# Edge-attention graph network layer over heterogeneous nodes with running softmax sums

A Trainium2 kernel in raw Bass, and a series of changes to it. Each change is traced through the code, then its result is given.

The kernel builds a table of projected node features and scores, then walks 400000 edges as 125 chunks of 25 tiles, five chunks per loop trip, with one program per engine. For each chunk the tensor engine picks destination scores into `ps_pick` with one-hot matmuls, forms messages in `ps_msg`, counts destinations in `ps_signs`, and selects some source rows of the next chunk into `ps_sel`; gathers fill the other rows of `gath`. The vector engine reduces the picks, takes the selected rows through `sel_prod`, computes attention arguments against the running maximum `mrun`, and scans weighted messages into `sums`. The scalar engine does the exponentials and signs and stores the rows. Semaphores such as `pick_mm`, `sel_mm`, `sel_read` and `msg_used` order the engines, while `dve_step`, through `done`, `step` and `need`, orders the vector engine against itself.

## The inputs

The reference program's inputs, by name, type and shape:

~~~text
x: float32 [12500, 32]
src: int32 [400000]
dst: int32 [400000]
edge_attr_16: float32 [400000, 16]
edge_type_8: int32 [400000]
node_type_4: int32 [12500]
L0_gnn_hetero_w: float32 [4, 32, 32]
L0_gnn_hetero_b: float32 [4, 32]
L0_gnn_edge_type_emb: float32 [8, 16]
L0_gnn_edge_attr_w: float32 [16, 16]
L0_gnn_att_w: float32 [96, 1]
L0_gnn_lin_w: float32 [48, 32]
~~~

## The kernel

This version passes the check below. Parts that the changes do not touch are left out, as marked.

~~~python
import concourse.bass as bass
from concourse import mybir
from contextlib import ExitStack
N_NODES = 12500
N_EDGES = 400000
F_IN = 32
F_EDGE = 16
N_NODE_TYPES = 4
N_EDGE_TYPES = 8
SLOPE = 0.2
P = 128
EPP = N_EDGES // P
NPP = -(-N_NODES // P)
N_PAD = P * NPP
T = 25
CHUNKS = EPP // T
U = 5
ITERS = CHUNKS // U
TURN = T // 5
AHEAD = 2
BLOCK = 5
BPC = T // BLOCK
N_BLOCKS = N_EDGES // BLOCK
NO_ROWS = 10
DIGITS = (98, 4, 4, 8, 8)
DIGIT_AT = (0, 98, 102, 106, 114)
KD = sum(DIGITS)
LO = 128
PICK_T = 4
PICKS = -(-T // PICK_T)
SIGNS_AFTER = PICKS - 2
PART_AT = (0, 12, 24, T)
TS = (2, 2, 2, 2, 2)
TS_BEFORE = (0, 2, 4, 6, 8)
TS_ITER = sum(TS)
TSM = max(TS)
SEL = CHUNKS * TSM
G = 5
TG = T // G
YW = F_IN + 2
NG = 7
GN = NPP // NG
VW = F_IN + 1
RW = F_IN + 3
HALF = VW - F_IN // 2
META = 2 * T + 1
BIG = 3.0e38
OUT_OF = -float(2 ** 126)
ROUND = 12582912.0
N7 = 7
NODE_ITERS = NPP // N7
WARM_UP = 14
MB = N7 * N_NODE_TYPES
def gnn_kernel(nc, x, meta, dst_rows, dst_tmajor, type_tmajor, sel_src, row_edges, row_last, edge_attr_t, node_type,
               hetero_wT, hetero_bT, edge_type_emb, edge_attr_w, att_w, lin_w, out):
    fp32, bf16, i32 = mybir.dt.float32, mybir.dt.bfloat16, mybir.dt.int32
    ALU, ACT, AX = mybir.AluOpType, mybir.ActivationFunctionType, mybir.AxisListType
    ds = bass.ds
    table_dram = nc.dram_tensor("table_dram", (N_PAD, YW), fp32, kind="Internal").ap()
    digit_dram = nc.dram_tensor("digit_dram", (len(DIGITS), CHUNKS, T * P), bf16, kind="Internal").ap()
    score_dram = nc.dram_tensor("score_dram", (N_PAD,), fp32, kind="Internal").ap()
    sel_code_dram = nc.dram_tensor("sel_code_dram", (CHUNKS, TSM * P), mybir.dt.float16, kind="Internal").ap()
    rows_dram = nc.dram_tensor("rows_dram", (N_EDGES + N_PAD * BLOCK, RW), fp32, kind="Internal").ap()
# ... lines 64 to 68 left out
    with ctx:
        def sb(name, shape, dt=fp32):
            return ctx.enter_context(nc.sbuf_tensor(name, shape, dt))
        def sem(name):
            return ctx.enter_context(nc.semaphore(name))
# ... lines 74 to 101 left out
        table = node_buf[:, 0:NPP * YW].rearrange("p (n f) -> p n f", f=YW)
        def in_node_buf(at, shape, parts=P):
            size = shape[0] * shape[1]
            return node_buf[0:parts, at:at + size].rearrange("p (a b) -> p a b", b=shape[1])
# ... lines 106 to 109 left out
        hm = [sb(f"hm{k}", [P, N7, P]) for k in range(2)]
        hmask = [sb(f"hmask{k}", [P, MB]) for k in range(2)]
        hmT = [sb(f"hmT{k}", [P, N7 * P]) for k in range(2)]
        maskT = [sb(f"maskT{k}", [MB, P]) for k in range(2)]
        s_node = sb("s_node", [P, NPP])
        s_full = sb("s_full", [P, LO])
        s_dst = sb("s_dst", [P, LO])
        lo_digit = [sb(f"lo_digit{k}", [P, LO]) for k in range(3)]
        out_of = sb("out_of", [P, LO])
        row_base = sb("row_base", [P, 6])
        row_code = sb("row_code", [P, 1])
        digit_pen = sb("digit_pen", [P, 3])
        type_col = sb("type_col", [P, 1])
# ... lines 123 to 125 left out
        dst_i = hi_f[:].bitcast(i32)
        meta_sb = [sb(f"meta{u}", [P, META], i32) for u in range(U)]
        attr_sb = [sb(f"attr{u}", [G * F_EDGE, TG * P]) for u in range(U)]
        hib_sb = [sb(f"hib{u}", [P, T * P], bf16) for u in range(U)]
        gath = [sb(f"gath{u}", [P, T, YW]) for u in range(U)]
        rows = [sb(f"rows{u}", [P, T, RW]) for u in range(U)]
        onehot = sb("onehot", [P, -(-EPP // 2)])
        onehot_last = sb("onehot_last", [P, (T - PART_AT[2]) * P])
        digit_i = node_buf[:, 0:EPP].bitcast(i32)
        digit_b = [onehot[:].bitcast(bf16)[:, 0:EPP], *(b[:, 0:EPP] for b in hib_sb[1:])]
        type_i = h[:].rearrange("p n f -> p (n f)")[:, 0:EPP].bitcast(i32)
        eae_s = in_node_buf(0, [2, TG * P // 2], G * F_EDGE)
        eae = in_node_buf(TG * P, [2, TG * P // 2], G * F_EDGE)
        dstc = [sb(f"dstc{u}", [P, T + 1]) for u in range(U)]
        hic = [sb(f"hic{u}", [P, BPC]) for u in range(U)]
        loc = [sb(f"loc{u}", [P, BPC]) for u in range(U)]
        sign_hi = hi_f[:, 0:BPC * P // 2].bitcast(bf16).rearrange("p (t m) -> p t m", m=P)
        sign_lo = hi_f[:, BPC * P // 2:BPC * (P + NPP) // 2].bitcast(bf16).rearrange("p (t m) -> p t m", m=NPP)
        pen = sb("pen", [P, T])
        dscore = sb("dscore", [P, T])
        alpha = sb("alpha", [P, T])
        mrun = sb("mrun", [P, T + 1])
        args = sb("args", [P, 2, T])
        wts = sb("wts", [P, 2, T])
        keep = sb("keep", [P, VW, T + 1])
        sums = sb("sums", [P, VW, T + 1])
        sel_code = sb("sel_code", [P, SEL], mybir.dt.float16)
        sel_node = sb("sel_node", [P, SEL])
        code_sb = [dst_f[:, (NG + u) * (TSM * P // 2):(NG + u + 1) * (TSM * P // 2)].bitcast(mybir.dt.float16)
                   for u in range(U)]
        sel_onehot = dst_f[:, 0:NG * TSM * P // 2].bitcast(bf16).rearrange("p (g e) -> p g e", g=NG)
        onehot_parts = [onehot[:, 0:PART_AT[1] * P], dst_f[:, NG * TSM * P // 2 + U * TSM * P // 2:][:, 0:PART_AT[1] * P], onehot_last[:]]
        sel_mask = sb("sel_mask", [P, TSM, GN])
        sel_prod = h[:].rearrange("p n f -> p (n f)")[:, T * NPP:T * NPP + VW * GN].rearrange("p (f n) -> p f n", n=GN)
        table_group = [table[:, g * GN:(g + 1) * GN, 0:VW].rearrange("p n f -> p f n") for g in range(NG)]
        part_rest = [b[:].rearrange("p a b -> p (a b)")[:, 0:VW * GN].rearrange("p (f n) -> p f n", n=GN)
                     for b in (*rows, *hm)]
        def part_of(k, g):
            return parts[:, k, g, :].rearrange("p (f n) -> p f n", n=GN)
# ... lines 165 to 201 left out
        def bank(name, n=1):
            return ctx.enter_context(nc.psum_tensor(name, [P, n, 512], fp32))
        ps_attr = bank("ps_attr", 2)
        ps_msg = bank("ps_msg", 2)
        ps_pick = bank("ps_pick", 2)
        ps_misc = bank("ps_misc", 2)
        ps_sel = ps_misc[:, 0, 0:VW * GN]
        terms = ps_misc[:, 1, 0:HALF * (T + 1)].rearrange("p (f t) -> p f t", t=T + 1)
        halves = ((0, F_IN // 2), (F_IN // 2, VW))
        ps_signs = ps_pick[:, 1, 0:NPP]
        msg_parts = [(ps_msg[:, b, 0:n * VW].rearrange("p (t f) -> p t f", f=VW), slice(3 * G * b, 3 * G * b + n))
                     for b, n in enumerate((3 * G, 2 * G))]
        ps_hmT = [ps_attr, ps_pick]
        weights_in = sem("weights_in")
        zeroed = sem("zeroed")
# ... lines 217 to 315 left out
        def count(n):
            return n + 1
        def selected(i, u):
            return i * TS_ITER + TS_BEFORE[u]
        def start_at_one(eng, *sems):
            for s in sems:
                eng.sem_inc(s, 1)
        def is_unsorted(eng):
            eng.wait_ge(unsorted_ready, 1)
            return eng.value_load(unsorted_i[0:1, 0:1], min_val=0, max_val=1)
        block = ctx.enter_context(nc.Block())
        @block.sync
        def _(sp):
            def load_hib(c, u):
                for k, (n, at) in enumerate(zip(DIGITS, DIGIT_AT)):
                    sp.dma_start(hib_sb[u][at:at + n, :], digit_dram[k, ds(c, 1), :].rearrange("a e -> (a e)")
                                 .partition_broadcast(n)).then_inc(hib_in[u], 16)
            def load_code(c, u):
                sp.dma_start(code_sb[u], sel_code_dram[ds(c, 1), :].rearrange("a e -> (a e)")
                             .partition_broadcast(P)).then_inc(code_in[u], 16)
            def load_attr(c, u):
                sp.dma_start(attr_sb[u][:], edge_attr_t[:, ds(c, 1), :].rearrange("k a m -> k (a m)")).then_inc(
                    attr_in[u], 16)
# ... lines 339 to 364 left out
            sp.dma_start(type_i, type_tmajor).then_inc(type_in, 16)
            sp.dma_start(dst_f[:].bitcast(i32), dst_rows).then_inc(dst_in, 16)
            sp.wait_ge(s_node_out, 16)
            sp.dma_start(s_full[0:DIGITS[0], :], score_dram.rearrange("(p n) -> p n", n=LO)).then_inc(s_full_in, 16)
            for k in range(len(DIGITS)):
                sp.wait_ge(digit_ready, k + 1)
                sp.dma_start(digit_dram[k].rearrange("c (a b) -> (c a b)", a=1).rearrange("(p e) -> p e", p=P),
                             digit_b[k]).then_inc(digits_out, 16)
            sp.dma_start(sel_tmp[0].bitcast(i32), sel_src).then_inc(sel_in, 16)
            sp.wait_ge(digits_out, 16 * len(DIGITS))
# ... lines 375 to 383 left out
            with sp.Fori(1, ITERS) as i:
                for u in range(U):
                    sp.wait_ge(sums_ready, count(i * U + u + 1 - U))
                    sp.dma_start(meta_sb[u][:], meta[:, ds(i * U + u, 1), :].rearrange("p a m -> p (a m)")).then_inc(
                        meta_in[u], 16)
# ... lines 389 to 393 left out
            flag = is_unsorted(sp)
            sp.wait_ge(sel_mm, count(ITERS * TS_ITER))
            sp.dma_start(x_sb, x).then_inc(x_in, 16)
            with sp.If(flag < 1):
                sp.dma_start(tails[:], rows_pm[:, EPP - 1, :]).then_inc(tails_in, 16)
                sp.wait_ge(tails_in, 16)
            with sp.If(flag >= 1):
# ... lines 401 to 414 left out
        def _(pool):
# ... lines 416 to 421 left out
            for tile, base, step, mult in ((part, 0, 0, 1), (free98, 0, 1, 0), (free128, 0, 1, 0),
# ... lines 423 to 425 left out
                nc.gpsimd.iota(tile[:], [[step, tile.shape[1]]], base=base, channel_multiplier=mult,
                               allow_small_or_imprecise_dtypes=True).then_inc(consts, 1)
            for k, pattern in enumerate(([[1, 4], [0, 32]], [[0, 4], [1, 4], [0, 8]], [[0, 16], [1, 8]])):
                nc.gpsimd.iota(lo_digit[k][:], pattern, base=0, channel_multiplier=0,
                               allow_small_or_imprecise_dtypes=True).then_inc(consts, 1)
            pool.wait_ge(table_out, 16)
            pool.wait_ge(node_rows_out, 16)
# ... lines 433 to 486 left out
        def _(act):
# ... lines 488 to 493 left out
            nc.scalar.copy(node_w[:], ps_misc[:, 0, 0:YW])
            nc.scalar.copy(node_b[:], ps_misc[0:MB, 0, YW:2 * YW]).then_inc(node_w_sb, 1)
            act.wait_ge(var_ready, 1)
            nc.scalar.sqrt(stat[:, 3, :], stat[:, 2, :]).then_inc(dev_ready, 1)
# ... lines 498 to 511 left out
            for g in range(NG):
                act.wait_ge(rest_ready, NG + g + 1)
                last = nc.scalar.copy(part_of(2, g), part_rest[g])
            last.then_inc(parts_ready, 1)
# ... lines 516 to 518 left out
            def scale_attr(c):
                act.wait_ge(attr_mm, c + 1)
                act.wait_ge(eae_ready, count(c))
                nc.scalar.mul(eae_s, ps_attr[0:G * F_EDGE, :, 0:TG * P // 2], SLOPE).then_inc(eae_scaled, 1)
            def chunk(i, u, final):
                c = i * U + u
                act.wait_ge(places_ready, c + 1)
                act.wait_ge(signs_mm, count(c))
                for t in range(BPC):
                    nc.scalar.activation(sign_hi[:, t, :], half128[:], ACT.Sign, bias=hic[u][:, t:t + 1],
                                         scale=-1.0)
                    last = nc.scalar.activation(sign_lo[:, t, :], half128[:, 0:NPP], ACT.Sign,
                                                bias=loc[u][:, t:t + 1], scale=-1.0)
                last.then_inc(signs_ready, 1)
                act.wait_ge(args_ready, c + 1)
                nc.scalar.activation(wts[:], args[:], ACT.Exp).then_inc(exp_done, 1)
                act.wait_ge(stored[u], i * 16 + 1)
                nc.scalar.copy(rows[u][:, :, VW], mrun[:, 1:T + 1])
                nc.scalar.copy(rows[u][:, :, VW + 1], dstc[u][:, 1:T + 1])
                act.wait_ge(exp_done, c + 1)
                act.wait_ge(sums_ready, count(c))
                nc.scalar.copy(keep[:, :, 1:T + 1], wts[:, 1:2, :].broadcast_to([P, VW, T])).then_inc(
                    keep_ready, 1)
                if not final:
                    scale_attr(c + 1)
                act.wait_ge(sums_ready, count(c + 1))
                nc.scalar.copy(rows[u][:, :, 0:VW], sums[:, :, 1:T + 1].rearrange("p f t -> p t f")).then_inc(
                    rows_sums, 1)
                act.wait_ge(rows_sums, count(c + 1))
                act.dma_start(rows_pm[:, ds(c * T, T), :], rows[u][:]).then_inc(stored[u], 16)
            scale_attr(0)
# ... lines 550 to 565 left out
        def _(pe):
# ... lines 567 to 571 left out
            nc.tensor.matmul(ps_misc[0:MB, 0, YW:2 * YW], het_bT7[:].rearrange("f a b -> f (a b)"), scores_w[:],
                             start=True, stop=True).then_inc(node_w_mm, 1)
            pe.wait_ge(consts, 2)
            pe.wait_ge(node_w_sb, 1)
            pe.wait_ge(node_b7_ready, 2)
            def transposes(n, k):
                pe.wait_ge(hm_ready, n + 1)
                if not isinstance(n, int) or n:
                    pe.wait_ge(hmT_sb, n)
                    pe.wait_ge(maskT_sb, n)
                nc.tensor.transpose(ps_msg[0:MB, k, 0:P], hmask[k][:], ident[:])
                for j in range(N7):
                    last = nc.tensor.transpose(ps_hmT[k][:, j // 4, j % 4 * P:(j % 4 + 1) * P], hm[k][:, j, :],
                                               ident[:])
                last.then_inc(hmT_mm, 1)
            def products(n, k):
                pe.wait_ge(hmT_sb, count(n + 1))
                pe.wait_ge(maskT_sb, count(n + 1))
                pe.wait_ge(tab_sb, n + 1)
                nc.tensor.matmul(ps_misc[:, k, 0:N7 * YW], maskT[k][:], node_b7[:].rearrange("p a b -> p (a b)"),
                                 start=True, stop=False)
                for j in range(N7):
                    last = nc.tensor.matmul(ps_misc[:, k, j * YW:(j + 1) * YW], hmT[k][:, j * P:(j + 1) * P],
                                            node_w[:], start=False, stop=(j == N7 - 1))
                last.then_inc(tab_mm, 1)
# ... lines 597 to 610 left out
            pe.wait_ge(falls_ready, 1)
            nc.tensor.matmul(ps_misc[:, 0, 0:1], before_me[:], falls[:, 0:1], start=True, stop=True).then_inc(
                falls_mm, 1)
            pe.wait_ge(s_parts, 1)
            pe.wait_ge(diag_in, 3 * G * 16)
            def select(i, u, j):
                pe.wait_ge(sel_onehot_ready if j else sel_first_ready, i * U + u + 1)
                pe.wait_ge(sel_read, count(selected(i, u) + j))
                for g in range(NG):
                    for k in range(3):
                        last = nc.tensor.matmul(ps_sel, sel_onehot[:, g, j * P:(j + 1) * P],
                                                parts[:, k, g, :], start=(g == 0 and k == 0),
                                                stop=(g == NG - 1 and k == 2))
                last.then_inc(sel_mm, 1)
            def dst_scores(c, g):
                pe.wait_ge(onehot_ready, c + 1)
                pe.wait_ge(picked, count(c * PICKS + (g - 1 if g else 0)))
                if g == 1:
                    pe.wait_ge(signs_summed, count(c))
                for t in range(g * PICK_T, min(T, (g + 1) * PICK_T)):
                    j = t - g * PICK_T
                    k = t // PART_AT[1]
                    at = (t - PART_AT[k]) * P
                    last = nc.tensor.matmul(ps_pick[:, g % 2, j * LO:(j + 1) * LO],
                                            onehot_parts[k][0:KD, at:at + P], s_dst[0:KD, :],
                                            start=True, stop=True)
                last.then_inc(pick_mm, 1)
            def attr_product(i, u):
                pe.wait_ge(attr_in[u], (i + 1) * 16)
                for b in range(2):
                    last = nc.tensor.matmul(ps_attr[0:G * F_EDGE, b, 0:TG * P // 2], attr_w[:],
                                            attr_sb[u][:, b * (TG * P // 2):(b + 1) * (TG * P // 2)],
                                            start=True, stop=True)
                last.then_inc(attr_mm, 1)
            def chunk(i, u, final):
                c = i * U + u
                after = (i if u < U - 1 else i + 1, (u + 1) % U)
                dst_scores(c, 0)
                dst_scores(c, 1)
                if not final:
                    select(*after, 0)
                dst_scores(c, 2)
                dst_scores(c, 3)
                pe.wait_ge(eae_ready, count(c + 1))
                if not final:
                    attr_product(*after)
                pe.wait_ge(msg_used, count(2 * c))
                eae_flat = eae.rearrange("k a b -> k (a b)")
                for g in range(TG):
                    last = nc.tensor.matmul(ps_msg[:, g // 3, g % 3 * G * VW:(g % 3 + 1) * G * VW],
                                            eae_flat[:, g * P:(g + 1) * P], msg_w[:], start=True, stop=True)
                last.then_inc(msg_mm, 1)
                for g in range(4, PICKS):
                    dst_scores(c, g)
                pe.wait_ge(signs_ready, c + 1)
                pe.wait_ge(picked, count(c * PICKS + SIGNS_AFTER + 1))
                for t in range(BPC):
                    last = nc.tensor.matmul(ps_signs, sign_hi[:, t, :], sign_lo[:, t, :], start=(t == 0),
                                            stop=(t == BPC - 1))
                last.then_inc(signs_mm, 1)
                if not final:
                    select(*after, 1)
            attr_product(0, 0)
            pe.wait_ge(parts_ready, 1)
            for j in range(TS[0]):
                select(0, 0, j)
            with pe.Fori(0, ITERS - 1) as i:
                for u in range(U):
# ... lines 679 to 687 left out
            with pe.If(flag < 1):
                pe.wait_ge(tails_in, 16)
                pe.wait_ge(head_idx_ready, 1)
                nc.tensor.transpose(ps_misc[:, 0, 0:P], mtail[:], ident[:]).then_inc(mtail_mm, 1)
                pe.wait_ge(texp_done, 1)
                nc.tensor.transpose(ps_misc[:, 0, P:2 * P], wtail[:], ident[:]).then_inc(wtailT_mm, 1)
                pe.wait_ge(wtailT_sb, 1)
                nc.tensor.matmul(ps_misc[:, 0, 2 * P:2 * P + VW], wtailT[:], tails[:, 0:VW], start=True,
                                 stop=True).then_inc(tsum_mm, 1)
            with pe.If(flag >= 1):
                with pe.Fori(0, EPP) as t:
                    pe.wait_ge(merge_keys, t + 1)
                    nc.tensor.transpose(ps_misc[:, 0, 0:P], mtail[:], ident[:])
                    nc.tensor.transpose(ps_misc[:, 0, P:2 * P], contrib[:], ident[:]).then_inc(merge_keys_mm, 1)
                    pe.wait_ge(merge_exp, t + 1)
                    nc.tensor.transpose(ps_misc[:, 1, 0:P], wtail[:], ident[:]).then_inc(merge_wT_mm, 1)
                    pe.wait_ge(merge_wT_sb, t + 1)
                    nc.tensor.matmul(ps_misc[:, 1, 2 * P:2 * P + VW], wtailT[:], tile_rows[:, 0:VW], start=True,
                                     stop=True).then_inc(merge_sum_mm, 1)
        @block.vector
        def _(dve):
# ... lines 709 to 712 left out
            def done(ins, at=0):
                steps[0] += 1
                ins.then_inc(dve_step, 1)
                dve.wait_ge(dve_step, at + steps[0])
            def step(ins):
                steps[0] += 1
                ins.then_inc(dve_step, 1)
                return steps[0]
            def need(k, at):
                dve.wait_ge(dve_step, at + k)
            def stage(own_steps):
                taken = [0]
                def stage_done(ins, at=0):
                    taken[0] += 1
                    ins.then_inc(own_steps, 1)
                    dve.wait_ge(own_steps, at + taken[0])
                return stage_done
            def dst_first(u):
                return dstc[u][:, 1:T + 1].rearrange("p (a b) -> p a b", b=BLOCK)[:, :, 0]
            placed = [0]
            def place(n, i, u, at=0):
                if n == 0:
                    dve.wait_ge(meta_in[u], (i + 1) * 16)
                    placed[0] = step(v.tensor_copy(dstc[u][:], meta_sb[u][:, T:2 * T + 1]))
                    return
                need(placed[0], at)
                if n == 1:
                    placed[0] = step(v.tensor_scalar(hic[u][:], dst_first(u), 1.0 / NPP, 0.5 / NPP - 0.5,
                                                     ALU.mult, ALU.add))
                elif n == 2:
                    placed[0] = step(v.tensor_scalar(hic[u][:], hic[u][:], ROUND, ROUND, ALU.add, ALU.subtract))
                else:
                    v.scalar_tensor_tensor(loc[u][:], hic[u][:], -float(NPP), dst_first(u), ALU.mult,
                                           ALU.add).then_inc(places_ready, 1)
            v.memset(keep[:, :, 0:1], 0.0)
            v.memset(sums[:], 0.0).then_inc(zeros_ready, 1)
            v.memset(sign_sums[:], 0.0)
            v.memset(no_rows[:, :, 0:VW], 0.0)
# ... lines 751 to 753 left out
            dve.wait_ge(weights_in, 9 * 16)
            v.tensor_copy(het_bT7[:], het_bT[:].unsqueeze(1).broadcast_to([F_IN, N7, N_NODE_TYPES])).then_inc(
                node_b7_ready, 1)
            dve.wait_ge(x_in, 32)
# ... lines 758 to 777 left out
            v.tensor_tensor(node_b7[:], node_b[:].unsqueeze(1).broadcast_to([MB, N7, YW]),
                            group_sel[:].unsqueeze(2).broadcast_to([MB, N7, YW]), ALU.mult).then_inc(node_b7_ready, 1)
            def by_type(n, k):
                v.tensor_tensor(hm[k][:].rearrange("p n (k f) -> p n k f", f=F_IN),
                                h[:, ds(n * N7, N7), :].unsqueeze(2).broadcast_to([P, N7, N_NODE_TYPES, F_IN]),
                                tmask[:, ds(n * N7, N7), :].unsqueeze(3).broadcast_to([P, N7, N_NODE_TYPES, F_IN]),
                                ALU.mult)
                v.tensor_copy(hmask[k][:].rearrange("p (n k) -> p n k", k=N_NODE_TYPES),
                              tmask[:, ds(n * N7, N7), :]).then_inc(hm_ready, 1)
            def from_psum(n, k):
                dve.wait_ge(hmT_mm, n + 1)
                dve.wait_ge(tab_mm, n + 1)
                v.tensor_copy(maskT[k][:], ps_msg[0:MB, k, 0:P]).then_inc(maskT_sb, 1)
            def table_rows(n, k):
                dve.wait_ge(tab_mm, n + 3)
                v.tensor_scalar(table[:, ds(n * N7, N7), :],
                                ps_misc[:, k, 0:N7 * YW].rearrange("p (n f) -> p n f", f=YW), 1.0, None,
                                ALU.mult).then_inc(tab_sb, 1)
# ... lines 796 to 806 left out
            def div98(to, src):
                done(v.tensor_scalar(to, src, 1.0 / NPP, 0.5 / NPP - 0.5, ALU.mult, ALU.add))
                done(v.tensor_scalar(to, to, ROUND, ROUND, ALU.add, ALU.subtract))
# ... lines 810 to 814 left out
            for g in range(NG):
                dve.wait_ge(part_copied, g + 1)
                v.tensor_tensor(part_rest[g], table_group[g], part_of(0, g), ALU.subtract).then_inc(rest_ready, 1)
            for g in range(NG):
                dve.wait_ge(part_copied, NG + g + 1)
                v.tensor_tensor(part_rest[g], part_rest[g], part_of(1, g), ALU.subtract).then_inc(rest_ready, 1)
            dve.wait_ge(dst_in, 32)
            dve.wait_ge(table_out, 16)
            for k, (shift, mask) in enumerate(((7, 127), (5, 3), (3, 3), (0, 7))):
                done(v.tensor_scalar(digit_i, dst_i, shift, mask, ALU.logical_shift_right, ALU.bitwise_and))
                v.tensor_copy(digit_b[k], digit_i).then_inc(digit_ready, 1)
                dve.wait_ge(digit_ready, k + 1)
            dve.wait_ge(type_in, 16)
            v.tensor_copy(digit_b[4], type_i).then_inc(digit_ready, 1)
            dve.wait_ge(digit_ready, 5)
            dve.wait_ge(sel_in, 16)
# ... lines 831 to 858 left out
            done(v.tensor_scalar(type_row[:], types8[:], row_code[:], row_base[:, 3:4], ALU.is_equal, ALU.mult))
            done(v.tensor_scalar(type_row[:], type_row[:], 1.0 / DIGITS[3], row_base[:, 5:6], ALU.mult, ALU.mult))
            done(v.tensor_tensor(type_row[:], type_row[:], type_score[:], ALU.mult))
            done(v.tensor_reduce(type_col[:], type_row[:], AX.X, ALU.add))
            dve.wait_ge(s_full_in, 16)
            done(v.tensor_scalar(s_full[:], s_full[:], type_col[:], None, ALU.add))
            v.tensor_tensor(s_dst[:], s_full[:], out_of[:], ALU.add).then_inc(s_parts, 1)
            for n in range(4):
                place(n, 0, 0)
            v.tensor_scalar(half128[:], free128[:], 0.5, None, ALU.add)
            done(v.tensor_scalar(wtail[:], free128[:], part[:, 0:1], None, ALU.subtract))
            v.tensor_scalar(mtail[:], wtail[:], 1.0, None, ALU.is_equal)
            done(v.tensor_scalar(wtailT[:], wtail[:], -(P - 1.0), None, ALU.is_equal))
            done(v.tensor_tensor(mtail[:], wtailT[:], mtail[:], ALU.subtract))
# ... lines 873 to 898 left out
            done(v.scalar_tensor_tensor(contrib[:], rlast[:], redge[:, 0:1], contrib[:], ALU.is_equal, ALU.mult))
            def select_onehots(u, tiles, ready):
                for g in range(NG):
                    last = v.tensor_scalar(sel_onehot[:, g, tiles], code_sb[u][:, tiles], part_group[:, g:g + 1],
                                           None, ALU.is_equal)
                last.then_inc(ready, 1)
            def select_first(i, u):
                c = i * U + u
                dve.wait_ge(code_in[u], (i + 1) * 16)
                if not isinstance(c, int) or c:
                    dve.wait_ge(sel_mm, count(selected(i, u) - TS[u - 1] + 1))
                select_onehots(u, slice(0, P), sel_first_ready)
            def select_others(i, u):
                c = i * U + u
                dve.wait_ge(sel_mm, count(selected(i, u)))
                select_onehots(u, slice(P, TS[u] * P), sel_onehot_ready)
                return step(v.tensor_tensor(sel_mask[:], sel_node[:, ds(c * TSM, TSM)].unsqueeze(2).broadcast_to(
                    [P, TSM, GN]), free98[:, 0:GN].unsqueeze(1).broadcast_to([P, TSM, GN]), ALU.is_equal))
            def take_product(i, u, j):
                dve.wait_ge(sel_mm, count(selected(i, u) + j + 1))
                v.tensor_tensor(sel_prod, ps_sel.rearrange("p (f n) -> p f n", n=GN),
                                sel_mask[:, j:j + 1, :].broadcast_to([P, VW, GN]), ALU.mult).then_inc(sel_read, 1)
            def take_sum(i, u, j):
                dve.wait_ge(sel_read, count(selected(i, u) + j + 1))
                return step(v.tensor_reduce(gath[u][:, T - 1 - j, 0:VW], sel_prod, AX.X, ALU.add))
            def picks(c, g):
                dve.wait_ge(pick_mm, count(c * PICKS + g + 1))
                tiles = slice(g * PICK_T, min(T, (g + 1) * PICK_T))
                n = tiles.stop - tiles.start
                v.tensor_reduce(dscore[:, tiles], ps_pick[:, g % 2, 0:n * LO].rearrange("p (t m) -> p t m", m=LO),
                                AX.X, ALU.max).then_inc(picked, 1)
            def sum_signs(c):
                dve.wait_ge(signs_mm, count(c + 1))
                dve.wait_ge(signs_summed, count(c))
                v.tensor_tensor(sign_sums[:], sign_sums[:], ps_signs, ALU.add).then_inc(signs_summed, 1)
            def dst_onehot(i, u):
                dve.wait_ge(hib_in[u], (i + 1) * 16 * len(DIGITS))
                for k, part_of_it in enumerate(onehot_parts):
                    tiles = slice(PART_AT[k] * P, PART_AT[k + 1] * P)
                    last = v.tensor_scalar(part_of_it[0:KD, :], hib_sb[u][0:KD, tiles], row_code[0:KD, :], None,
                                           ALU.is_equal)
                last.then_inc(onehot_ready, 1)
            def chunk(i, u, at, final):
                c = i * U + u
                after = (i if u < U - 1 else i + 1, (u + 1) % U)
                k_pen = step(v.tensor_tensor(pen[:], dstc[u][:, 1:T + 1], dstc[u][:, 0:T], ALU.is_equal))
                picks(c, 0)
                need(k_pen, at)
                step(v.tensor_scalar(pen[:], pen[:], BIG, BIG, ALU.mult, ALU.subtract))
                picks(c, 1)
                dve.wait_ge(eae_scaled, c + 1)
                dve.wait_ge(msg_mm, count(c))
                v.tensor_tensor(eae, eae_s, ps_attr[0:G * F_EDGE, :, 0:TG * P // 2], ALU.max).then_inc(
                    eae_ready, 1)
                if not final:
                    k_sel = select_others(*after)
                    need(k_sel, at)
                    take_product(*after, 0)
                picks(c, 2)
                if not final:
                    take_sum(*after, 0)
                    if not isinstance(i, int) or c + 2 < CHUNKS:
                        select_first(i if u < U - 2 else i + 1, (u + 2) % U)
                for g in range(3, PICKS):
                    picks(c, g)
                if not final:
                    dst_onehot(*after)
                dve.wait_ge(gathered[u], (i + 1) * (16 * (T - TS[u])))
                dve.wait_ge(msg_mm, count(c + 1))
                for part_of_it, tiles in msg_parts:
# ... lines 969 to 971 left out
                dve.wait_ge(msg_added, count(c + 1))
                dve.wait_ge(picked, count((c + 1) * PICKS))
                for part_of_it, tiles in msg_parts:
                    last = v.tensor_tensor(alpha[:, tiles], part_of_it[:, :, F_IN], dscore[:, tiles], ALU.add)
# ... lines 976 to 985 left out
                need(k, at)
                v.tensor_tensor(args[:, 1, :], args[:, 1, :], mrun[:, 1:T + 1], ALU.subtract).then_inc(
                    args_ready, 1)
                if not final:
                    place(1, *after, at)
                sum_signs(c)
                dve.wait_ge(sums_ready, count(c))
                if not final:
                    place(2, *after, at)
                    place(3, *after, at)
                for n, (f0, f1) in enumerate(halves):
                    fn = min(f1, F_IN)
                    v.tensor_copy(terms[:, 0:f1 - f0, 0:1], sums[:, f0:f1, T:T + 1])
                    if n == 0:
                        dve.wait_ge(exp_done, c + 1)
                    else:
                        v.tensor_copy(terms[:, F_IN - f0, 1:T + 1], wts[:, 0, :])
                    for part_of_it, tiles in msg_parts:
                        last = v.tensor_tensor(
                            terms[:, 0:fn - f0, 1 + tiles.start:1 + tiles.stop].rearrange("p f t -> p t f"),
                            part_of_it[:, :, f0:fn], wts[:, 0, tiles].unsqueeze(2).broadcast_to(
                                [P, tiles.stop - tiles.start, fn - f0]), ALU.mult)
                    last.then_inc(msg_used, 1)
                    if n == 0:
                        dve.wait_ge(keep_ready, c + 1)
                        dve.wait_ge(rows_sums, count(c))
                    dve.wait_ge(msg_used, count(2 * c + n + 1))
                    last = v.tensor_tensor_scan(sums[:, f0:f1, :].rearrange("p f t -> p (f t)"),
                                                keep[:, f0:f1, :].rearrange("p f t -> p (f t)"),
                                                terms[:, 0:f1 - f0, :].rearrange("p f t -> p (f t)"), 0.0, ALU.mult, ALU.add)
                    if n == 0:
                        need(step(last), at)
                last.then_inc(sums_ready, 1)
                if not final:
                    take_product(*after, 1)
                    take_sum(*after, 1)
            dve.wait_ge(table_out, 16)
            select_first(0, 0)
            need(select_others(0, 0), 0)
            dst_onehot(0, 0)
            for j in range(TS[0]):
                take_product(0, 0, j)
                need(take_sum(0, 0, j), 0)
            select_first(0, 1)
            before = steps[0]
            STEPS = U * 12 + TS_ITER
            with dve.Fori(0, ITERS - 1) as i:
                for u in range(U):
                    chunk(i, u, i * STEPS, False)
            assert steps[0] == before + STEPS
            steps[0] = before + STEPS * (ITERS - 1)
            for u in range(U):
                chunk(ITERS - 1, u, 0, u == U - 1)
# ... lines 1039 to 1055 left out
            with dve.If(flag < 1):
                joined_step = stage(join_step)
                dve.wait_ge(tails_in, 16)
                v.tensor_copy(mtail[:], tails[:, VW:VW + 1].broadcast_to([P, P])).then_inc(head_idx_ready, 1)
                dve.wait_ge(mtail_mm, 1)
                joined_step(v.tensor_tensor(mtail[:], ps_misc[:, 0, 0:P], contrib[:], ALU.mult))
# ... lines 1062 to 1066 left out
                joined_step(v.tensor_tensor(fix[:, 1:2], own[:, VW:VW + 1], fix[:, 0:1], ALU.subtract))
                v.tensor_scalar(mtail[:], mtail[:], fix[:, 0:1], None, ALU.subtract).then_inc(targs_ready, 1)
                dve.wait_ge(wtailT_mm, 1)
                v.tensor_copy(wtailT[:], ps_misc[:, 0, P:2 * P]).then_inc(wtailT_sb, 1)
                v.tensor_copy(joined[:, VW:VW + 1], fix[:, 0:1])
                v.tensor_copy(joined[:, VW + 1:RW], own[:, VW + 1:RW])
# ... lines 1073 to 1075 left out
            with dve.If(flag >= 1):
# ... lines 1077 to 1079 left out
                STEPS = 14
                with dve.Fori(0, EPP) as t:
# ... lines 1082 to 1092 left out
                    v.tensor_copy(mtail[:], mg[:, 3:4].broadcast_to([P, P]))
                    v.tensor_copy(contrib[:], tile_rows[:, VW:VW + 1].broadcast_to([P, P])).then_inc(merge_keys, 1)
                    v.tensor_scalar(merge_idx[:, 0:1], tile_rows[:, VW + 1:RW], float(BLOCK), float(N_EDGES),
                                    ALU.mult, ALU.add).then_inc(merge_idx_ready, 1)
# ... lines 1097 to 1111 left out
                    v.tensor_tensor(fix[:, 1:2], own[:, VW:VW + 1], fix[:, 0:1], ALU.subtract)
                    v.tensor_scalar(mtail[:], mtail[:], fix[:, 0:1], None, ALU.subtract).then_inc(merge_args, 1)
                    dve.wait_ge(merge_wT_mm, t + 1)
                    v.tensor_copy(wtailT[:], ps_misc[:, 1, 0:P]).then_inc(merge_wT_sb, 1)
                    v.tensor_copy(joined[:, VW:VW + 1], fix[:, 0:1])
                    v.tensor_copy(joined[:, VW + 1:RW], tile_rows[:, VW + 1:RW])
# ... lines 1118 to 1140 left out
def kernel(x, src, dst, edge_attr_16, edge_type_8, node_type_4, L0_gnn_hetero_w, L0_gnn_hetero_b,
# ... lines 1142 to 1178 left out
    for name in list(arrays):
        arrays[name] = np.ascontiguousarray(arrays[name])
        args.append(nc.dram_tensor(name, arrays[name].shape, mybir.dt.from_np(arrays[name].dtype),
                                   kind="ExternalInput").ap())
    out = nc.dram_tensor("out_dram", (P, NPP, F_IN), mybir.dt.float32, kind="ExternalOutput").ap()
# ... lines 1184 to 1187 left out
~~~

## The check

Each version is built for the chip and then run in the instruction-level simulator with its race detector on. The run must end, and the outputs must be finite and agree with the reference within bounds. A version can fail by a data race (a PSUM bank conflict among them), a semaphore race, a deadlock, NaN or inf, wrong values, a read of memory that it has not written, or a refusal by the build. The simulator fills memory that was never written with NaN and refuses most reads of bytes that still belong to an earlier tile.

## Change 1, to the kernel above

~~~diff
--- before.py
+++ after.py
@@ -29,7 +29,6 @@
 PICK_T = 4
 PICKS = -(-T // PICK_T)
 SIGNS_AFTER = PICKS - 2
-PART_AT = (0, 12, 24, T)
 TS = (2, 2, 2, 2, 2)
 TS_BEFORE = (0, 2, 4, 6, 8)
 TS_ITER = sum(TS)
@@ -113,7 +112,8 @@
         maskT = [sb(f"maskT{k}", [MB, P]) for k in range(2)]
         s_node = sb("s_node", [P, NPP])
         s_full = sb("s_full", [P, LO])
-        s_dst = sb("s_dst", [P, LO])
+        s_rest = sb("s_rest", [P, LO])
+        s_dst = sb("s_dst", [P, 3, LO], bf16)
         lo_digit = [sb(f"lo_digit{k}", [P, LO]) for k in range(3)]
         out_of = sb("out_of", [P, LO])
         row_base = sb("row_base", [P, 6])
@@ -129,10 +129,9 @@
         hib_sb = [sb(f"hib{u}", [P, T * P], bf16) for u in range(U)]
         gath = [sb(f"gath{u}", [P, T, YW]) for u in range(U)]
         rows = [sb(f"rows{u}", [P, T, RW]) for u in range(U)]
-        onehot = sb("onehot", [P, -(-EPP // 2)])
-        onehot_last = sb("onehot_last", [P, (T - PART_AT[2]) * P])
+        onehot = sb("onehot", [P, T * P], bf16)
         digit_i = node_buf[:, 0:EPP].bitcast(i32)
-        digit_b = [onehot[:].bitcast(bf16)[:, 0:EPP], *(b[:, 0:EPP] for b in hib_sb[1:])]
+        digit_b = [onehot[:, 0:EPP], *(b[:, 0:EPP] for b in hib_sb[1:])]
         type_i = h[:].rearrange("p n f -> p (n f)")[:, 0:EPP].bitcast(i32)
         eae_s = in_node_buf(0, [2, TG * P // 2], G * F_EDGE)
         eae = in_node_buf(TG * P, [2, TG * P // 2], G * F_EDGE)
@@ -154,7 +153,6 @@
         code_sb = [dst_f[:, (NG + u) * (TSM * P // 2):(NG + u + 1) * (TSM * P // 2)].bitcast(mybir.dt.float16)
                    for u in range(U)]
         sel_onehot = dst_f[:, 0:NG * TSM * P // 2].bitcast(bf16).rearrange("p (g e) -> p g e", g=NG)
-        onehot_parts = [onehot[:, 0:PART_AT[1] * P], dst_f[:, NG * TSM * P // 2 + U * TSM * P // 2:][:, 0:PART_AT[1] * P], onehot_last[:]]
         sel_mask = sb("sel_mask", [P, TSM, GN])
         sel_prod = h[:].rearrange("p n f -> p (n f)")[:, T * NPP:T * NPP + VW * GN].rearrange("p (f n) -> p f n", n=GN)
         table_group = [table[:, g * GN:(g + 1) * GN, 0:VW].rearrange("p n f -> p f n") for g in range(NG)]
@@ -629,11 +627,10 @@
                     pe.wait_ge(signs_summed, count(c))
                 for t in range(g * PICK_T, min(T, (g + 1) * PICK_T)):
                     j = t - g * PICK_T
-                    k = t // PART_AT[1]
-                    at = (t - PART_AT[k]) * P
-                    last = nc.tensor.matmul(ps_pick[:, g % 2, j * LO:(j + 1) * LO],
-                                            onehot_parts[k][0:KD, at:at + P], s_dst[0:KD, :],
-                                            start=True, stop=True)
+                    for k in range(3):
+                        last = nc.tensor.matmul(ps_pick[:, g % 2, j * LO:(j + 1) * LO],
+                                                onehot[0:KD, t * P:(t + 1) * P], s_dst[0:KD, k, :],
+                                                start=(k == 0), stop=(k == 2))
                 last.then_inc(pick_mm, 1)
             def attr_product(i, u):
                 pe.wait_ge(attr_in[u], (i + 1) * 16)
@@ -862,7 +859,12 @@
             done(v.tensor_reduce(type_col[:], type_row[:], AX.X, ALU.add))
             dve.wait_ge(s_full_in, 16)
             done(v.tensor_scalar(s_full[:], s_full[:], type_col[:], None, ALU.add))
-            v.tensor_tensor(s_dst[:], s_full[:], out_of[:], ALU.add).then_inc(s_parts, 1)
+            done(v.tensor_copy(s_dst[:, 0, :], s_full[:]))
+            done(v.tensor_tensor(s_rest[:], s_full[:], s_dst[:, 0, :], ALU.subtract))
+            done(v.tensor_copy(s_dst[:, 1, :], s_rest[:]))
+            done(v.tensor_tensor(s_rest[:], s_rest[:], s_dst[:, 1, :], ALU.subtract))
+            done(v.tensor_copy(s_dst[:, 2, :], s_rest[:]))
+            v.tensor_tensor(s_dst[:, 0, :], s_dst[:, 0, :], out_of[:], ALU.add).then_inc(s_parts, 1)
             for n in range(4):
                 place(n, 0, 0)
             v.tensor_scalar(half128[:], free128[:], 0.5, None, ALU.add)
@@ -933,11 +935,8 @@
                 v.tensor_tensor(sign_sums[:], sign_sums[:], ps_signs, ALU.add).then_inc(signs_summed, 1)
             def dst_onehot(i, u):
                 dve.wait_ge(hib_in[u], (i + 1) * 16 * len(DIGITS))
-                for k, part_of_it in enumerate(onehot_parts):
-                    tiles = slice(PART_AT[k] * P, PART_AT[k + 1] * P)
-                    last = v.tensor_scalar(part_of_it[0:KD, :], hib_sb[u][0:KD, tiles], row_code[0:KD, :], None,
-                                           ALU.is_equal)
-                last.then_inc(onehot_ready, 1)
+                v.tensor_scalar(onehot[0:KD, :], hib_sb[u][0:KD, :], row_code[0:KD, :], None, ALU.is_equal).then_inc(
+                    onehot_ready, 1)
             def chunk(i, u, at, final):
                 c = i * U + u
                 after = (i if u < U - 1 else i + 1, (u + 1) % U)
~~~

The change splits `s_dst` into three bf16 parts, keeps the destination one-hot in a single bf16 `onehot`, and sums three matmuls per tile in `ps_pick`. Two things are to be checked: whether the three parts of `s_dst` are complete at `s_parts` and add up to the score plus `out_of`, and whether `dst_onehot` rewrites `onehot` only after the previous chunk's last `dst_scores` matmul.

Five of the six new vector lines are wrapped in `done`, which increments `dve_step` and waits for it, so each subtraction reads a finished part. bf16 carries 8 significant bits and fp32 24, so both remainders in `s_rest` are exact and the three parts add up to the score. The sixth line adds `out_of[:]` to part 0 in place: a zero leaves the part as it is, and `OUT_OF`, -2^126, swamps the score as it did in fp32. It carries `s_parts`, and parts 1 and 2 were waited for before it.

In `dst_scores` the three matmuls of a tile run back to back from `start=(k == 0)`. The Trainium skill's page "PSUM — Partial Sum Buffer" states that such a start clears status bits and not data, so finished tiles in that bank keep their sums.

`dst_onehot(*after)` follows `picks(c, 6)`, whose `pick_mm` wait is met by the last matmul of chunk c's seventh group. Matmuls complete in program order, so all 75 reads of `onehot` are over before it is rewritten.

Verdict: it passes the check.

Result: the version passed the check.

## Change 2, to the kernel above

~~~diff
--- before.py
+++ after.py
@@ -30,8 +30,8 @@
 PICKS = -(-T // PICK_T)
 SIGNS_AFTER = PICKS - 2
 PART_AT = (0, 12, 24, T)
-TS = (2, 2, 2, 2, 2)
-TS_BEFORE = (0, 2, 4, 6, 8)
+TS = (3, 3, 3, 3, 3)
+TS_BEFORE = (0, 3, 6, 9, 12)
 TS_ITER = sum(TS)
 TSM = max(TS)
 SEL = CHUNKS * TSM
@@ -143,10 +143,12 @@
         sign_lo = hi_f[:, BPC * P // 2:BPC * (P + NPP) // 2].bitcast(bf16).rearrange("p (t m) -> p t m", m=NPP)
         pen = sb("pen", [P, T])
         dscore = sb("dscore", [P, T])
+        msg = in_node_buf(2 * TG * P, [T, VW])
         alpha = sb("alpha", [P, T])
         mrun = sb("mrun", [P, T + 1])
         args = sb("args", [P, 2, T])
         wts = sb("wts", [P, 2, T])
+        terms = in_node_buf(2 * TG * P + T * VW, [VW, T + 1])
         keep = sb("keep", [P, VW, T + 1])
         sums = sb("sums", [P, VW, T + 1])
         sel_code = sb("sel_code", [P, SEL], mybir.dt.float16)
@@ -154,7 +156,9 @@
         code_sb = [dst_f[:, (NG + u) * (TSM * P // 2):(NG + u + 1) * (TSM * P // 2)].bitcast(mybir.dt.float16)
                    for u in range(U)]
         sel_onehot = dst_f[:, 0:NG * TSM * P // 2].bitcast(bf16).rearrange("p (g e) -> p g e", g=NG)
-        onehot_parts = [onehot[:, 0:PART_AT[1] * P], dst_f[:, NG * TSM * P // 2 + U * TSM * P // 2:][:, 0:PART_AT[1] * P], onehot_last[:]]
+        onehot_parts = [onehot[:, 0:PART_AT[1] * P],
+                        *(node_buf[:, 2 * TG * P + (k0 - PART_AT[1]) * P:2 * TG * P + (k1 - PART_AT[1]) * P]
+                          for k0, k1 in zip(PART_AT[1:], PART_AT[2:]))]
         sel_mask = sb("sel_mask", [P, TSM, GN])
         sel_prod = h[:].rearrange("p n f -> p (n f)")[:, T * NPP:T * NPP + VW * GN].rearrange("p (f n) -> p f n", n=GN)
         table_group = [table[:, g * GN:(g + 1) * GN, 0:VW].rearrange("p n f -> p f n") for g in range(NG)]
@@ -660,6 +664,8 @@
                     last = nc.tensor.matmul(ps_msg[:, g // 3, g % 3 * G * VW:(g % 3 + 1) * G * VW],
                                             eae_flat[:, g * P:(g + 1) * P], msg_w[:], start=True, stop=True)
                 last.then_inc(msg_mm, 1)
+                if not final:
+                    select(*after, 1)
                 for g in range(4, PICKS):
                     dst_scores(c, g)
                 pe.wait_ge(signs_ready, c + 1)
@@ -669,7 +675,7 @@
                                             stop=(t == BPC - 1))
                 last.then_inc(signs_mm, 1)
                 if not final:
-                    select(*after, 1)
+                    select(*after, 2)
             attr_product(0, 0)
             pe.wait_ge(parts_ready, 1)
             for j in range(TS[0]):
@@ -956,10 +962,15 @@
                     take_product(*after, 0)
                 picks(c, 2)
                 if not final:
-                    take_sum(*after, 0)
+                    k_take = take_sum(*after, 0)
                     if not isinstance(i, int) or c + 2 < CHUNKS:
                         select_first(i if u < U - 2 else i + 1, (u + 2) % U)
-                for g in range(3, PICKS):
+                picks(c, 3)
+                if not final:
+                    need(k_take, at)
+                    take_product(*after, 1)
+                    k_take = take_sum(*after, 1)
+                for g in range(4, PICKS):
                     picks(c, g)
                 if not final:
                     dst_onehot(*after)
@@ -1017,8 +1028,9 @@
                         need(step(last), at)
                 last.then_inc(sums_ready, 1)
                 if not final:
-                    take_product(*after, 1)
-                    take_sum(*after, 1)
+                    need(k_take, at)
+                    take_product(*after, 2)
+                    take_sum(*after, 2)
             dve.wait_ge(table_out, 16)
             select_first(0, 0)
             need(select_others(0, 0), 0)
~~~

The change selects three tiles per chunk on the tensor engine instead of two, and moves two parts of `onehot_parts` into `node_buf`. Two things are to be checked: whether those parts overlap no live bytes of `node_buf`, such as `eae_s` and `eae`, and whether each `select` into `ps_sel` is paired with one `take_product` of the same tile, without a circular wait between `sel_mm` and `sel_read`.

`eae_s` and `eae` fill columns 0 to 1280 of `node_buf`. The second part of `onehot_parts` has 12 tiles, 1280 to 2816, and the third has one, 2816 to 2944. The diff adds no use of `msg`, and `terms` is bound again to `ps_misc[:, 1, ...]` before the engine programs, so neither view writes there. `digit_i` was read behind `digit_ready` waits, and `dst_onehot` rewrites the parts only after `picks(c, 6)`. No live bytes overlap.

PE issues `select` for tiles 0, 1 and 2 in each chunk and DVE takes 0, 1 and 2. Tile j waits `sel_read` for j products of its chunk, and product j waits `sel_mm` for j + 1 selects, so each read of the single bank falls between two writes.

Before `select(*after, 1)`, PE needs `picks` 0 and 1, `eae_ready` and product 0, all issued on DVE ahead of product 1. Before `select(*after, 2)` it needs `picks` up to 5, product 1 and the signs, all issued ahead of product 2. No circle forms. Each later product sits behind `need(k_take, at)`, and `TS_ITER` of 15 counts the three sums.

Verdict: it passes the check.

Result: the version passed the check.

## Change 3, on top of change 1

~~~diff
--- before.py
+++ after.py
@@ -29,8 +29,8 @@
 PICK_T = 4
 PICKS = -(-T // PICK_T)
 SIGNS_AFTER = PICKS - 2
-TS = (2, 2, 2, 2, 2)
-TS_BEFORE = (0, 2, 4, 6, 8)
+TS = (3, 3, 3, 3, 3)
+TS_BEFORE = (0, 3, 6, 9, 12)
 TS_ITER = sum(TS)
 TSM = max(TS)
 SEL = CHUNKS * TSM
@@ -657,6 +657,8 @@
                     last = nc.tensor.matmul(ps_msg[:, g // 3, g % 3 * G * VW:(g % 3 + 1) * G * VW],
                                             eae_flat[:, g * P:(g + 1) * P], msg_w[:], start=True, stop=True)
                 last.then_inc(msg_mm, 1)
+                if not final:
+                    select(*after, 1)
                 for g in range(4, PICKS):
                     dst_scores(c, g)
                 pe.wait_ge(signs_ready, c + 1)
@@ -666,7 +668,7 @@
                                             stop=(t == BPC - 1))
                 last.then_inc(signs_mm, 1)
                 if not final:
-                    select(*after, 1)
+                    select(*after, 2)
             attr_product(0, 0)
             pe.wait_ge(parts_ready, 1)
             for j in range(TS[0]):
@@ -958,7 +960,11 @@
                     take_sum(*after, 0)
                     if not isinstance(i, int) or c + 2 < CHUNKS:
                         select_first(i if u < U - 2 else i + 1, (u + 2) % U)
-                for g in range(3, PICKS):
+                picks(c, 3)
+                if not final:
+                    take_product(*after, 1)
+                    k_take = take_sum(*after, 1)
+                for g in range(4, PICKS):
                     picks(c, g)
                 if not final:
                     dst_onehot(*after)
~~~

The change raises `TS` to three tiles per chunk, adding a `select` after the message matmuls and a take of tile 1 after `picks(c, 3)`. Two things are to be checked: whether `take_sum` has read `sel_prod` before the next `take_product` overwrites it, and whether the takes in `chunk` consume every tile that `select` puts in `ps_sel`, each after its own `sel_mm` count.

`take_sum(*after, 0)` reads `sel_prod`, a view of `h`, and adds to `dve_step`, but its step number is dropped. `take_product(*after, 1)` then writes the same 33 * 14 = 462 columns. Between them `select_first` waits `code_in` and `sel_mm`, `picks(c, 3)` waits `pick_mm`, and the product waits `sel_mm`; none waits for `dve_step`. On the PE side `select(*after, 1)` waits `sel_read`, which proves only that the first product finished, and `dst_scores(c, 3)` needs only `picks` 0 and 1. `picks(c, 2)` and the sum come after that product, so nothing orders the sum's read before the overwrite. This is a data race on `h`, met in chunk 0.

The Trainium skill's page "VectorE: DVE Perf Modes" reports that one intervening instruction removed a stale read. Eight stand between here, so harm from this race on a chip is unlikely; the check's ordering rule is what breaks.

The takes have a second fault. The closing pair still has index 1, so no take in `chunk` waits for tile 2 in `ps_sel`, and row 22 of the next chunk's `gath` gets no selection. That code comes later in the same chunk.

Verdict: it fails with a data race.

Result: the version failed with a data race.

~~~text
RaceCondition: Single-core race (core 0)
WRITE(h) without proper synchronization with prior op READ(h) which is DVE instruction #219, but this WRITE is only synchronized with DVE instructions through #217.
Prior Instruction I-4609 : DVE TensorReduce wait:S[sel_read]>=R[DVE_tmp_4600] out=[dt.float32@gath1_set+816:[[850, 128], [1, 33]]] in=[dt.float32@h_set+2450:[[3136, 128], [14, 33], [1, 14]]] op=AluOpType.add axis=AxisListType.X  update:S[dve_step]++1
Current Instruction I-4630 : DVE TensorTensor wait:S[sel_mm]>=R[DVE_tmp_4627] out=[dt.float32@h_set+2450:[[3136, 128], [1, 462]]] in=[dt.float32@ps_misc_set:[[1024, 128], [1, 462]], dt.float32@sel_mask_set+14:[[42, 128], [0, 33], [1, 14]]] op=AluOpType.mult  update:S[sel_read]++1
~~~

## Change 4, on top of change 1

~~~diff
--- before.py
+++ after.py
@@ -29,8 +29,8 @@
 PICK_T = 4
 PICKS = -(-T // PICK_T)
 SIGNS_AFTER = PICKS - 2
-TS = (2, 2, 2, 2, 2)
-TS_BEFORE = (0, 2, 4, 6, 8)
+TS = (3, 3, 3, 3, 3)
+TS_BEFORE = (0, 3, 6, 9, 12)
 TS_ITER = sum(TS)
 TSM = max(TS)
 SEL = CHUNKS * TSM
@@ -657,6 +657,8 @@
                     last = nc.tensor.matmul(ps_msg[:, g // 3, g % 3 * G * VW:(g % 3 + 1) * G * VW],
                                             eae_flat[:, g * P:(g + 1) * P], msg_w[:], start=True, stop=True)
                 last.then_inc(msg_mm, 1)
+                if not final:
+                    select(*after, 1)
                 for g in range(4, PICKS):
                     dst_scores(c, g)
                 pe.wait_ge(signs_ready, c + 1)
@@ -666,7 +668,7 @@
                                             stop=(t == BPC - 1))
                 last.then_inc(signs_mm, 1)
                 if not final:
-                    select(*after, 1)
+                    select(*after, 2)
             attr_product(0, 0)
             pe.wait_ge(parts_ready, 1)
             for j in range(TS[0]):
@@ -955,10 +957,15 @@
                     take_product(*after, 0)
                 picks(c, 2)
                 if not final:
-                    take_sum(*after, 0)
+                    k_take = take_sum(*after, 0)
                     if not isinstance(i, int) or c + 2 < CHUNKS:
                         select_first(i if u < U - 2 else i + 1, (u + 2) % U)
-                for g in range(3, PICKS):
+                picks(c, 3)
+                if not final:
+                    need(k_take, at)
+                    take_product(*after, 1)
+                    k_take = take_sum(*after, 1)
+                for g in range(4, PICKS):
                     picks(c, g)
                 if not final:
                     dst_onehot(*after)
~~~

The change raises `TS` to three tiles per chunk, adds a `select` after the message matmuls, and takes tile 1 after `picks(c, 3)` behind `need(k_take, at)`. Two things are to be checked: whether the takes in `chunk` write every row of `gath` that the selection must supply, and whether each `take_product` overwrites `sel_prod` only after the preceding `take_sum` has finished.

`chunk` takes indices 0, 1 and again 1, and `take_sum` writes row `T - 1 - j`, so rows 24, 23 and 23. PE selects tiles 0, 1 and 2, so row 22 of `gath` is never supplied inside the loop.

The repeated index also chooses the wrong wait. The first product of tile 1 raises `sel_read` enough to release `select(*after, 2)`, whose 7 * 3 = 21 matmuls write `ps_misc[:, 0, 0:VW * GN]` after the signs. The closing `take_product(*after, 1)` waits `sel_mm` at `count(selected(i, u) + 2)`, which `select(*after, 1)` already met. DVE's latest point on PE is `signs_mm` in `sum_signs`, ahead of all 21 matmuls. The read of `ps_misc` and those writes share a bank with no order between them: a PSUM bank conflict, real on the chip too. It is met at the end of chunk 0, while the missing row would first be read in chunk 1.

`sel_prod` itself is safe. `need(k_take, at)` guards the middle product, and `need(step(last), at)` in the scan, a later step than the second sum, guards the closing one.

Verdict: it fails with a data race.

Result: the version failed with a data race.

~~~text
PsumBankConflict: PSUM bank conflict (core 0): DVE READ(ps_misc) and the earlier PE WRITE(ps_misc) both use PSUM bank 6, partitions 0-31, and nothing orders them: the earlier instruction is PE instruction #456 and engine DVE is only synchronized with PE instructions through #435. Two engines may not access one 2048-byte PSUM bank within the same 32-partition quadrant at the same time, reads included and whether or not their bytes overlap (here partitions 0-127 on PE and 0-127 on DVE): the bank is one single-ported RAM per partition and the hardware does not arbitrate. On trn2 the NEFF runs to completion and NRT reports TRAINIUM_NC_ERROR_TYPE_PSUM_COLLISION (NRT_EXEC_COMPLETED_WITH_ERR, code 1004), a colliding read can return corrupted data and a colliding Activation or DVE write is mostly dropped; measured for every pairing of a PE write, an Activation read or write and a DVE read or write in one block, clean across quadrants and across banks. Order the two with a semaphore wait, or put them on different banks. (neuron-cc's scheduler fences such pairs, in a pass concourse does not run; Tile serializes the accesses to each PSUM bank.)
[cut]
~~~

## Change 5, on top of change 2

~~~diff
--- before.py
+++ after.py
@@ -130,7 +130,6 @@
         gath = [sb(f"gath{u}", [P, T, YW]) for u in range(U)]
         rows = [sb(f"rows{u}", [P, T, RW]) for u in range(U)]
         onehot = sb("onehot", [P, -(-EPP // 2)])
-        onehot_last = sb("onehot_last", [P, (T - PART_AT[2]) * P])
         digit_i = node_buf[:, 0:EPP].bitcast(i32)
         digit_b = [onehot[:].bitcast(bf16)[:, 0:EPP], *(b[:, 0:EPP] for b in hib_sb[1:])]
         type_i = h[:].rearrange("p n f -> p (n f)")[:, 0:EPP].bitcast(i32)
@@ -143,12 +142,10 @@
         sign_lo = hi_f[:, BPC * P // 2:BPC * (P + NPP) // 2].bitcast(bf16).rearrange("p (t m) -> p t m", m=NPP)
         pen = sb("pen", [P, T])
         dscore = sb("dscore", [P, T])
-        msg = in_node_buf(2 * TG * P, [T, VW])
         alpha = sb("alpha", [P, T])
         mrun = sb("mrun", [P, T + 1])
         args = sb("args", [P, 2, T])
         wts = sb("wts", [P, 2, T])
-        terms = in_node_buf(2 * TG * P + T * VW, [VW, T + 1])
         keep = sb("keep", [P, VW, T + 1])
         sums = sb("sums", [P, VW, T + 1])
         sel_code = sb("sel_code", [P, SEL], mybir.dt.float16)
@@ -962,12 +959,11 @@
                     take_product(*after, 0)
                 picks(c, 2)
                 if not final:
-                    k_take = take_sum(*after, 0)
+                    take_sum(*after, 0)
                     if not isinstance(i, int) or c + 2 < CHUNKS:
                         select_first(i if u < U - 2 else i + 1, (u + 2) % U)
                 picks(c, 3)
                 if not final:
-                    need(k_take, at)
                     take_product(*after, 1)
                     k_take = take_sum(*after, 1)
                 for g in range(4, PICKS):
@@ -1028,9 +1024,8 @@
                         need(step(last), at)
                 last.then_inc(sums_ready, 1)
                 if not final:
-                    need(k_take, at)
-                    take_product(*after, 2)
-                    take_sum(*after, 2)
+                    take_product(*after, 1)
+                    take_sum(*after, 1)
             dve.wait_ge(table_out, 16)
             select_first(0, 0)
             need(select_others(0, 0), 0)
~~~

The change deletes `onehot_last`, `msg` and the `node_buf` definition of `terms`, removes both waits on `k_take`, and gives the closing takes of `chunk` index 1. Two things are to be checked: whether `sel_prod` is still read by `take_sum` before the next `take_product` writes it, and whether the three takes per chunk match the three tiles that `select` leaves in `ps_sel`.

In the version it starts from, `need(k_take, at)` stood between `take_sum(*after, 0)` and `take_product(*after, 1)`. Now the sum's step number is discarded. The sum reads `sel_prod`, 462 columns inside `h`, and the product writes those columns. The waits left between them are `code_in` and `sel_mm` in `select_first`, `pick_mm` in `picks(c, 3)` and `sel_mm` in the product. The `select(*after, 1)` that feeds this `sel_mm` waited `sel_read` for the first product, and `picks(c, 2)` and the sum were issued after that. No wait in between covers the sum's completion, so the overwrite of `h` races with its read in chunk 0. Eight instructions stand in between, so harm on a chip is unlikely; the fault is against the check's ordering rule.

The tile count holds a second fault. The takes are 0, 1 and 1 against selected tiles 0, 1 and 2. The closing product is satisfied by the second select's `sel_mm` count, so its read of `ps_sel` is unordered with the third select, and row 22 of `gath` is not supplied. It stands at the end of `chunk`, after the race on `h`.

Verdict: it fails with a data race.

Result: the version failed with a data race.

~~~text
RaceCondition: Single-core race (core 0)
WRITE(h) without proper synchronization with prior op READ(h) which is DVE instruction #216, but this WRITE is only synchronized with DVE instructions through #214.
Prior Instruction I-4101 : DVE TensorReduce wait:S[sel_read]>=R[DVE_tmp_4092] out=[dt.float32@gath1_set+816:[[850, 128], [1, 33]]] in=[dt.float32@h_set+2450:[[3136, 128], [14, 33], [1, 14]]] op=AluOpType.add axis=AxisListType.X  update:S[dve_step]++1
Current Instruction I-4122 : DVE TensorTensor wait:S[sel_mm]>=R[DVE_tmp_4119] out=[dt.float32@h_set+2450:[[3136, 128], [1, 462]]] in=[dt.float32@ps_misc_set:[[1024, 128], [1, 462]], dt.float32@sel_mask_set+14:[[42, 128], [0, 33], [1, 14]]] op=AluOpType.mult  update:S[sel_read]++1
~~~
